# A change to a kernel

A Trainium2 kernel in Tile for eight cores. Each change is traced through the code before it is run; then its result is given, and at the end why.

## The inputs

From the reference program:

~~~python
kernel_name = 'mk_decoder_postln_d1_seqx_r8_27a9ef'
~~~

The reference program's inputs, by name, type and shape, before any split over the cores:

~~~text
x: bfloat16 [32, 128, 128]
ctx_1024: bfloat16 [32, 128, 128]
L0_attn_W_in: bfloat16 [512, 128]
L0_attn_conv_w: bfloat16 [256, 1, 4]
L0_attn_conv_b: bfloat16 [256]
L0_attn_W_x: bfloat16 [96, 256]
L0_attn_W_dt: bfloat16 [256, 64]
L0_attn_b_dt: bfloat16 [256]
L0_attn_A_log: bfloat16 [256, 16]
L0_attn_D_skip: bfloat16 [256]
L0_attn_W_out: bfloat16 [128, 256]
L0_xattn_W_Q: bfloat16 [128, 128]
L0_xattn_W_K: bfloat16 [128, 128]
L0_xattn_W_V: bfloat16 [128, 128]
L0_xattn_W_O: bfloat16 [128, 128]
L0_ffn_w_red: bfloat16 [128, 16]
L0_ffn_wg: bfloat16 [8, 16]
L0_ffn_w1: bfloat16 [8, 128, 512]
L0_ffn_b1: bfloat16 [8, 512]
L0_ffn_w2: bfloat16 [8, 512, 128]
L0_ffn_b2: bfloat16 [8, 128]
~~~

## The kernel

This version passes the check below.

~~~python
from concourse import bass, mybir
from concourse.kernels.custom_comms.mesh import tile_mesh_allgather_device
F32 = mybir.dt.float32
F32R = mybir.dt.float32r
BF = mybir.dt.bfloat16
F16 = mybir.dt.float16
AF = mybir.ActivationFunctionType
OP = mybir.AluOpType
AX = mybir.AxisListType
GROUPS = [list(range(8))]
ALL = ("core_a", "core_b", "hbm")
BIG = float(2 ** 29)
LNEXP = "natural_log_exp_and_others"
def input_shard_spec():
    return {
        "x": (ALL, None, None),
        "ctx_1024": (ALL, None, None),
        "L0_attn_W_dt": (ALL, None),
        "L0_attn_b_dt": (ALL,),
        "L0_attn_A_log": (ALL, None),
        "L0_attn_D_skip": (ALL,),
    }
def kernel(tc, ins, outs):
    nc = tc.nc
    out = outs[0]
    V, S, G, T, SY = nc.vector, nc.scalar, nc.gpsimd, nc.tensor, nc.sync
    def after(a, b):
        tc.add_manual_dep(a.ins, b.ins.name,
                          mybir.DependencyInfo(mybir.DependencyClass.NoSync, mybir.DependencyReason.DATA),
                          reason="order")
    with tc.sbuf_pool(name="sb", bufs=1) as sb:
        def tl(name, shape, dt=F32):
            return sb.tile(shape, dt, name=name)
        pre = S.preload_act_table_set(LNEXP)
        def load(name, shape, src, eng=SY):
            t = tl(name, shape, BF)
            eng.dma_start(out=t[:], in_=src)
            return t
        wd = load("wd", [32, 64], ins["L0_attn_W_dt"][:, :])
        wx = load("wx", [96, 256], ins["L0_attn_W_x"][:, :])
        bdt = tl("bdt", [32, 2], BF)
        V.memset(bdt[:], 0.0)
        SY.dma_start(out=bdt[:, 0:1], in_=ins["L0_attn_b_dt"][:].unsqueeze(1))
        al = load("al", [4, 128], ins["L0_attn_A_log"][:, :].rearrange("(g a) n -> g (a n)", g=4))
        xin = load("xin", [128, 4, 128], ins["x"][:, :, :].rearrange("b t d -> t b d"))
        wz = load("wz", [128, 2, 128], ins["L0_attn_W_in"][256:512, :].rearrange("(c e) d -> e c d", c=2))
        cin = load("cin", [128, 4, 128], ins["ctx_1024"][:, :, :].rearrange("b t d -> t b d"))
        wqkvo = tl("wqkvo", [128, 4, 128], BF)
        for i, n in enumerate("KVQO"):
            SY.dma_start(out=wqkvo[:, i, :], in_=ins["L0_xattn_W_" + n][:, :])
        dsk = load("dsk", [1, 32], ins["L0_attn_D_skip"][:].unsqueeze(0))
        wo_m = load("wo_m", [128, 256], ins["L0_attn_W_out"][:, :])
        wg = load("wg", [8, 16], ins["L0_ffn_wg"][:, :])
        wred = load("wred", [128, 16], ins["L0_ffn_w_red"][:, :])
        rep = tl("rep", [32, 32, 16], BF)
        V.memset(rep[:], 1.0)
        G.affine_select(out=rep[:], in_=rep[:], compare_op=OP.is_equal, fill=0.0, base=0,
                        pattern=[[-1, 32], [0, 16]], channel_multiplier=1)
        rep = rep[:].rearrange("e a n -> e (a n)")
        idb = tl("idb", [128, 128], BF)
        V.memset(idb[:], 1.0)
        G.affine_select(out=idb[:], in_=idb[:], compare_op=OP.is_equal, fill=0.0, base=0,
                        pattern=[[-1, 128]], channel_multiplier=1)
        mask = tl("mask", [128, 4, 32])
        V.memset(mask[:], 1.0)
        G.affine_select(out=mask[:], in_=mask[:], compare_op=OP.is_ge, fill=0.0, base=0,
                        pattern=[[128, 4], [-16, 32]], channel_multiplier=1)
        G.affine_select(out=mask[:], in_=mask[:], compare_op=OP.is_ge, fill=0.0, base=15,
                        pattern=[[-128, 4], [16, 32]], channel_multiplier=-1)
        tio = tl("tio", [128, 128])
        G.iota(tio[:], pattern=[[1, 128]], base=0, channel_multiplier=0,
               allow_small_or_imprecise_dtypes=True)
        e0 = tl("e0", [1, 128], BF)
        V.memset(e0[:], 0.0)
        V.memset(e0[:, 0:1], 1.0)
        eps = tl("eps", [128, 1])
        V.memset(eps[:], 1e-5)
        avg = tl("avg", [128, 128], BF)
        V.memset(avg[:], 1.0 / 128)
        sel = tl("sel", [96, 2, 128])
        V.memset(sel[:], 1.0)
        G.affine_select(out=sel[:].rearrange("r c (a n) -> r c a n", a=8), in_=sel[:].rearrange("r c (a n) -> r c a n", a=8),
                        compare_op=OP.is_equal, fill=0.0, base=-64,
                        pattern=[[-16, 2], [0, 8], [-1, 16]], channel_multiplier=1)
        hm = tl("hm", [128, 8])
        G.memset(hm[:], 1.0)
        G.affine_select(out=hm[:], in_=hm[:], compare_op=OP.is_ge, fill=0.0, base=0,
                        pattern=[[-16, 8]], channel_multiplier=1)
        G.affine_select(out=hm[:], in_=hm[:], compare_op=OP.is_ge, fill=0.0, base=15,
                        pattern=[[16, 8]], channel_multiplier=-1)
        tri = tl("tri", [128, 128])
        G.memset(tri[:], 1.0)
        G.affine_select(out=tri[:], in_=tri[:], compare_op=OP.is_ge, fill=0.0, base=0,
                        pattern=[[1, 128]], channel_multiplier=-1)
        pm_cm = tc.psum_pool(name="pm", bufs=1)
        pm = pm_cm.__enter__()
        TAG = dict(pwd="a", pt="v", pal="c", px="c", pwz="c", pu="a", pq="v", pct="c", pk="c", pwo="a", pv="v", py="c", pbc="c", prt="v", ps20="c", ps21="c", fil2="a", psc="c", pxs0="a", pxs1="v", ph10="c", ph11="c", pyT="a", ptr="a", pyb="v", poa="c", pob="c",
                   p10="a", p11="v", pvq0="c", pvq1="c", psum="a", pvar="v", pcx="c", pg="a", pxt="c", pr="v")
        def bank(name, shape, dt=F32):
            tag = TAG[name]
            return pm.tile(shape, dt, name=name, tag=tag, bufs=2 if tag == "c" else 1)
        def bank2(name, shape, dt=F32):
            return pm.tile(shape, dt, name=name, tag="d", bufs=2)
        EN = mybir.EngineType
        tc_cm = tc.manual_schedule(engines={EN.PE, EN.DVE, EN.Activation, EN.Pool})
        tc_cm.__enter__()
        dl = tl("dl", [64, 2], BF)
        dlf = tl("dlf", [96, 1])
        b1 = tl("b1", [128, 512], BF)
        b2 = tl("b2", [128, 128], BF)
        w1 = tl("w1", [128, 8, 512], BF)
        w2 = tl("w2", [128, 8, 4, 128], BF)
        G.memset(b1[:], 0.0)
        G.memset(b2[:], 0.0)
        SY.dma_start(out=b1[0:8, :], in_=ins["L0_ffn_b1"][:, :])
        SY.dma_start(out=b2[0:8, :], in_=ins["L0_ffn_b2"][:, :])
        pwd = bank("pwd", [64, 512])
        T.matmul(pwd[:], wd[:], rep, start=True, stop=True)
        wdt = tl("wdt", [64, 512], BF)
        S.copy(wdt[:], pwd[:])
        V.tensor_reduce(out=dlf[:], in_=wx[:], axis=AX.X, op=OP.add)
        V.tensor_copy(out=dl[:, 0:1], in_=dlf[0:64, :])
        V.tensor_tensor(out=dl[:, 1:2], in0=dlf[0:64, :], in1=dl[:, 0:1], op=OP.subtract)
        cen = tl("cen", [128, 128], BF)
        V.tensor_scalar(out=cen[:], in0=idb[:], scalar1=-1.0 / 128, scalar2=None, op0=OP.add)
        nid = tl("nid", [128, 128], BF)
        V.tensor_scalar(out=nid[:], in0=idb[:], scalar1=-1.0, scalar2=None, op0=OP.mult)
        id16 = tl("id16", [128, 128], F16)
        V.tensor_copy(out=id16[:], in_=idb[:])
        idf = tl("idf", [128, 128])
        G.tensor_copy(out=idf[:], in_=idb[:])
        pt = bank("pt", [128, 5, 2])
        for g in range(4):
            T.matmul(pt[:, g, :], rep[:, 128 * g:128 * g + 128], bdt[:], start=(g == 0), stop=False,
                     skip_group_check=True)
        for c in range(2):
            T.matmul(pt[:, 4, c:c + 1], sel[:, c, :], dlf[:], start=False, stop=True, skip_group_check=True)
        for g in range(4):
            T.matmul(pt[:, g, :], wdt[:, 128 * g:128 * g + 128], dl[:], start=False, stop=True, skip_group_check=True)
        pal = bank("pal", [128, 4], BF)
        T.transpose(pal[:], al[:], idb[0:4, 0:4])
        ea = tl("ea", [128, 4])
        S.activation(ea[:], pal[:], AF.Exp)
        t4 = tl("t4", [128, 4])
        V.tensor_reduce(out=t4[:], in_=pt[:, 0:4, :], axis=AX.X, op=OP.add)
        tm = tl("tm", [128, 4])
        V.tensor_scalar(out=tm[:], in0=t4[:], scalar1=30.0, scalar2=None, op0=OP.min)
        bc = tl("bc", [128, 2])
        V.tensor_copy(out=bc[:], in_=pt[:, 4, :])
        nea = tl("nea", [128, 4])
        V.tensor_scalar(out=nea[:], in0=ea[:], scalar1=1e30, scalar2=-1.0, op0=OP.min, op1=OP.mult)
        ex = tl("ex", [128, 4])
        S.activation(ex[:], tm[:], AF.Exp)
        l1 = tl("l1", [128, 4])
        S.activation(l1[:], ex[:], AF.Ln, bias=1.0)
        de = tl("de", [128, 4])
        V.tensor_tensor(out=de[:], in0=t4[:], in1=l1[:], op=OP.max)
        aa = tl("aa", [128, 4])
        V.tensor_tensor(out=aa[:], in0=nea[:], in1=de[:], op=OP.mult)
        pw = tl("pw", [128, 4, 128], F16)
        for g in range(4):
            a_p = S.activation(pw[:, g, :], tio[:], AF.Exp, scale=aa[:, g:g + 1])
        bcp = tl("bcp", [128, 1])
        V.tensor_tensor(out=bcp[:], in0=bc[:, 0:1], in1=bc[:, 1:2], op=OP.mult)
        px = bank("px", [128, 512], BF)
        for b in range(4):
            T.transpose(px[:, 128 * b:128 * b + 128], xin[:, b, :], idb[:])
        wv_ = tl("wv_", [128, 4])
        V.tensor_scalar(out=wv_[:], in0=de[:], scalar1=bcp[:], scalar2=None, op0=OP.mult)
        lw = tl("lw", [128, 4, 32])
        V.tensor_tensor(out=lw[:], in0=mask[:], in1=wv_[:].unsqueeze(2).to_broadcast([128, 4, 32]), op=OP.mult)
        lwh = tl("lwh", [128, 4, 32], BF)
        V.tensor_copy(out=lwh[:], in_=lw[:])
        lwl = tl("lwl", [128, 4, 32], BF)
        V.tensor_tensor(out=lwl[:], in0=lw[:], in1=lwh[:], op=OP.subtract)
        pwz = bank("pwz", [128, 2, 128], BF)
        for c in range(2):
            T.transpose(pwz[:, c, :], wz[:, c, :], idb[:])
        xT = tl("xT", [128, 512], BF)
        V.tensor_copy(out=xT[:], in_=px[:])
        wf = bank2("wf", [128, 2, 512])
        def warm(n):
            for k in range(n):
                T.matmul(wf[:, k % 2, 0:128], avg[:], idb[:], start=True, stop=True)
        warm(2)
        pu = bank("pu", [128, 32])
        for g in range(4):
            T.matmul(pu[:], pw[:, g, :], lwh[:, g, :], start=(g == 0), stop=False)
        T.matmul(pu[:], e0[:], dsk[:], start=False, stop=False)
        for g in range(4):
            T.matmul(pu[:], pw[:, g, :], lwl[:, g, :], start=False, stop=(g == 3))
        umine = tl("umine", [128, 32])
        V.tensor_copy(out=umine[:], in_=pu[:])
        wzT = tl("wzT", [128, 2, 128], BF)
        V.tensor_copy(out=wzT[:], in_=pwz[:])
        pct = bank2("pct", [128, 2, 1024], BF)
        for b in range(4):
            T.transpose(pct[:, 0, 128 * b:128 * b + 128], cin[:, b, :], idb[:])
        uall = tl("uall", [128, 8, 32])
        ys = tl("ys", [128, 8, 128], F16)
        G.memset(ys[64:128, 7, :], 0.0)
        rev = tl("rev", [128, 8])
        G.iota(rev[:], pattern=[[-1, 8]], base=8, channel_multiplier=0, allow_small_or_imprecise_dtypes=True)
        sid = tl("sid", [128, 8])
        G.iota(sid[:], pattern=[[128, 8]], base=0, channel_multiplier=1, allow_small_or_imprecise_dtypes=True)
        blk = tl("blk", [128, 7])
        G.iota(blk[:], pattern=[[64, 7]], base=0, channel_multiplier=0, allow_small_or_imprecise_dtypes=True)
        ei = tl("ei", [128, 1])
        G.iota(ei[:], pattern=[[1, 1]], base=0, channel_multiplier=1, allow_small_or_imprecise_dtypes=True)
        lin = tl("lin", [128, 8, 8])
        G.memset(lin[:], 1.0)
        G.affine_select(out=lin[:], in_=lin[:], compare_op=OP.is_ge, fill=0.0, base=0,
                        pattern=[[1, 8], [-1, 8]], channel_multiplier=0)
        trs = tl("trs", [128, 128], BF)
        G.memset(trs[:], 1.0)
        G.affine_select(out=trs[:], in_=trs[:], compare_op=OP.is_ge, fill=0.0, base=-1,
                        pattern=[[1, 128]], channel_multiplier=-1)
        oneb = tl("oneb", [128, 128], BF)
        G.memset(oneb[:], 1.0)
        oh = tl("oh", [128, 5, 8], BF)
        G.memset(oh[:], 0.0)
        c31 = tl("c31", [128, 8], BF)
        G.memset(c31[:], 0.0)
        G.memset(c31[0:1, :], 31.5)
        rg = tl("rg", [128, 4, 2, 9])
        G.memset(rg[:], 0.0)
        tile_mesh_allgather_device(tc, uall[:], umine[:], "R p f -> S p R f", replica_groups=GROUPS)
        vpad = tl("vpad", [128, 4, 8, 128], F16)
        G.memset(vpad[:].bitcast(F32), 0.0)
        ohs = idb[:, 0:8].unsqueeze(2).to_broadcast([128, 8, 64])
        wgf = tl("wgf", [8, 16])
        G.tensor_copy(out=wgf[:], in_=wg[:])
        wsq = tl("wsq", [8, 16])
        G.tensor_tensor(out=wsq[:], in0=wgf[:], in1=wgf[:], op=OP.mult)
        wredf = tl("wredf", [128, 16])
        G.tensor_copy(out=wredf[:], in_=wred[:])
        pz = bank2("pz", [128, 2, 512])
        for c in range(2):
            T.matmul(pz[:, c, :], wzT[:, c, :], xT[:], start=True, stop=True)
        sz = tl("sz", [128, 2, 512])
        a_sz = S.activation(sz[:], pz[:], AF.Silu)
        pq = bank("pq", [128, 3, 128], BF)
        for i in range(3):
            T.transpose(pq[:, i, :], wqkvo[:, i, :], idb[:])
        wqT = tl("wqT", [128, 128], F32R)
        wkT = tl("wkT", [128, 128], BF)
        wvT = tl("wvT", [128, 128], BF)
        cT = tl("cT", [128, 512], BF)
        V.tensor_copy(out=cT[:], in_=pct[:, 0, 0:512])
        V.tensor_copy(out=wkT[:], in_=pq[:, 0, :])
        V.tensor_copy(out=wvT[:], in_=pq[:, 1, :])
        pwo = bank("pwo", [128, 3, 128])
        for c in range(2):
            T.matmul(pwo[:, c, :], wo_m[:, 128 * c:128 * c + 128], cen[:], start=True, stop=True)
        T.matmul(pwo[:, 2, :], wqkvo[:, 3, :], cen[:], start=True, stop=True)
        woc = tl("woc", [128, 3, 128])
        V.tensor_copy(out=woc[:], in_=pwo[:])
        V.tensor_scalar(out=wqT[:], in0=pq[:, 2, :], scalar1=0.25, scalar2=None, op0=OP.mult)
        pkv = bank2("pkv", [128, 2, 512])
        pk = pkv[:, 0, :]
        T.matmul(pk, wkT[:], cT[:], start=True, stop=True)
        kT = tl("kT", [128, 512], F16)
        S.copy(kT[:], pk)
        pre2 = S.preload_act_table_set(LNEXP)
        after(pre2, a_sz)
        pv = pkv[:, 1, :].rearrange("p (b h d) -> p b h d", b=4, h=8)
        py = bank("py", [128, 2, 128])
        for c in range(2):
            T.matmul(py[:, c, :], uall[:, 4 * c:4 * c + 4, :], tri[:], start=True, stop=True)
        p1s = []
        for h in range(2):
            p1 = bank("p1%d" % h, [128, 256])
            T.matmul(p1[:], cen[:], xT[:, 256 * h:256 * h + 256], start=True, stop=False)
            p1s.append(p1)
        for b in range(4):
            T.matmul(pv[:, b, :, :], cT[:, 128 * b:128 * b + 128], wvT[:], start=True, stop=True)
        vd = vpad[:].rearrange("p b h d -> p (b h d)")
        vd = bass.AP(tensor=vd.tensor, offset=vd.offset, ap=[vd.ap[0], [1024, 4], [144, 8], [1, 16]])
        kpad = tl("kpad", [128, 8, 512], F16)
        def vcopy():
            S.copy(vd, pv)
        def kp(E, h):
            E.tensor_scalar(out=kpad[:, h, :], in0=kT[:], scalar1=hm[:, h:h + 1], scalar2=None, op0=OP.mult)
        kp(G, 7)
        kp(G, 6)
        io16 = tl("io16", [128, 960], F16)
        G.iota(io16[:], pattern=[[1, 960]], base=0, channel_multiplier=0, allow_small_or_imprecise_dtypes=True)
        for t in (w1[0:1, 0, 0:1], w2[0:1, 0, 0, 0:1]):
            G.tensor_copy(out=t, in_=uall[0:1, 0, 0:1])
        SY.dma_start(out=w1[:], in_=ins["L0_ffn_w1"][:, :, :].rearrange("e d f -> d e f"))
        SY.dma_start(out=w2[:], in_=ins["L0_ffn_w2"][:, :, :].rearrange("e (p c) d -> p e c d", c=4))
        gT = tl("gT", [128, 2, 2, 2, 128])
        x1 = tl("x1", [128, 512])
        qT = tl("qT", [128, 512], F16)
        for h in range(2):
            for c in range(2):
                V.tensor_tensor(out=gT[:, h, c, :, :],
                                in0=sz[:, c, 256 * h:256 * h + 256].rearrange("p (b t) -> p b t", b=2),
                                in1=py[:, c, :].unsqueeze(1).to_broadcast([128, 2, 128]), op=OP.mult)
            for c in range(2):
                T.matmul(p1s[h][:], woc[:, c, :], gT[:, h, c, :, :], start=False, stop=(c == 1))
        c1r, lnv, rs, sqs, pvq = ([None] * 2 for _ in range(5))
        def sqr(h):
            sqs[h] = tl("sq%d" % h, [128, 256], BF)
            S.activation(sqs[h][:], p1s[h][:], AF.Square)
        def c1c(h):
            c1r[h] = tl("c1r%d" % h, [128, 256], F32R)
            V.tensor_copy(out=c1r[h][:], in_=p1s[h][:])
        def var(h):
            pvq[h] = bank("pvq%d" % h, [128, 2, 256])
            T.matmul(pvq[h][:, 0, :], avg[:], sqs[h][:], start=True, stop=True)
        def qpr(h):
            T.matmul(pvq[h][:, 1, :], wqT[:], c1r[h][:], start=True, stop=True)
        def rstd(h):
            lnv[h] = tl("lnv%d" % h, [128, 256])
            S.activation(lnv[h][:], pvq[h][:, 0, :], AF.Ln, bias=eps[:])
            rs[h] = tl("rs%d" % h, [128, 256])
            S.activation(rs[h][:], lnv[h][:], AF.Exp, scale=-0.5)
        def qx(h):
            hs = slice(256 * h, 256 * h + 256)
            V.tensor_tensor(out=qT[:, hs], in0=pvq[h][:, 1, :], in1=rs[h][:], op=OP.mult)
        p1c = tl("p1c", [128, 512])
        def pcp(h):
            S.copy(p1c[:, 256 * h:256 * h + 256], p1s[h][:])
        def xx(h):
            hs = slice(256 * h, 256 * h + 256)
            G.tensor_tensor(out=x1[:, hs], in0=p1c[:, hs], in1=rs[h][:], op=OP.mult)
        kp(V, 0)
        kp(V, 1)
        sqr(0)
        c1c(0)
        var(0)
        qpr(0)
        kp(V, 2)
        sqr(1)
        c1c(1)
        rstd(0)
        var(1)
        qpr(1)
        kp(V, 3)
        vcopy()
        kp(V, 4)
        kp(V, 5)
        qx(0)
        rstd(1)
        pcp(0)
        pcp(1)
        xx(0)
        xx(1)
        gm = tl("gm", [128, 8])
        wss = tl("wss", [8, 1])
        V.tensor_reduce(out=wss[:], in_=wsq[:], axis=AX.X, op=OP.add)
        wn = tl("wn", [8, 1])
        V.tensor_scalar(out=wn[:], in0=wss[:], scalar1=1e-8, scalar2=None, op0=OP.max)
        wl = tl("wl", [8, 1])
        S.activation(wl[:], wn[:], AF.Ln)
        wr = tl("wr", [8, 1])
        S.activation(wr[:], wl[:], AF.Exp, scale=-0.5)
        wgn = tl("wgn", [8, 16])
        wgT = tl("wgT", [16, 8])
        wrT = tl("wrT", [16, 128])
        def gate1():
            V.tensor_scalar(out=wgn[:], in0=wgf[:], scalar1=wr[:], scalar2=None, op0=OP.mult)
        def gate2():
            prt = bank("prt", [128, 2, 128])
            T.transpose(prt[0:16, 0, 0:8], wgn[:], idf[0:8, 0:8])
            T.transpose(prt[0:16, 1, 0:128], wredf[:], idf[:])
            V.tensor_copy(out=wgT[:], in_=prt[0:16, 0, 0:8])
            V.tensor_copy(out=wrT[:], in_=prt[0:16, 1, 0:128])
            return prt
        def gate3(prt):
            T.matmul(prt[:, 0, 8:16], wrT[:], wgT[:], start=True, stop=True)
        def gate4(prt):
            V.tensor_copy(out=gm[:], in_=prt[:, 0, 8:16])
        x2 = tl("x2", [128, 512])
        x2t = tl("x2t", [128, 4, 128], F16)
        mx = tl("mx", [128, 4])
        lm = tl("lm", [128, 4, 8])
        le = tl("le", [128, 4, 8])
        tt = tl("tt", [128, 4, 8])
        im = tl("im", [128, 4])
        gt = tl("gt", [128, 4, 8])
        ps, ee, at, cx, p2, m1, ls, ri, lnv2, rs2, sq2 = ([None] * 4 for _ in range(11))
        with tc.sbuf_pool(name="sa", bufs=4) as sa:
            def st(name, shape, dt=F32):
                return sa.tile(shape, dt, name=name)
            def bsl(b):
                return slice(128 * b, 128 * b + 128)
            def halves(b):
                return [ps[b][0][:], ps[b][1][:]] if b == 2 else [ps[b][:, 0:4, :], ps[b][:, 4:8, :]]
            def SC(b):
                if b == 2:
                    ps[b] = [bank("ps2%d" % j, [128, 4, 128]) for j in range(2)]
                else:
                    ps[b] = bank2("ps", [128, 8, 128])
                for h in range(8):
                    T.matmul(halves(b)[h // 4][:, h % 4, :], kpad[:, h, bsl(b)], qT[:, bsl(b)], start=(h % 4 == 0),
                             stop=False, skip_group_check=True)
            def MX(b):
                m1[b] = st("m1", [128, 1, 128], BF)
                if b == 2:
                    m2 = st("m2", [128, 2, 128], BF)
                    for j in range(2):
                        V.tensor_reduce(out=m2[:, j, :], in_=ps[b][j][:].rearrange("p h q -> p q h"), axis=AX.X, op=OP.max)
                    V.tensor_tensor(out=m1[b][:, 0, :], in0=m2[:, 0, :], in1=m2[:, 1, :], op=OP.max)
                else:
                    V.tensor_reduce(out=m1[b][:, 0, :], in_=ps[b][:].rearrange("p h q -> p q h"), axis=AX.X, op=OP.max)
            def SUB(b):
                for j in range(2):
                    T.matmul(halves(b)[j], nid[:], m1[b][:].to_broadcast([128, 4, 128]),
                             start=False, stop=True, skip_group_check=True)
            def EX(b):
                ee[b] = st("ee", [128, 8, 128], F16)
                if b == 2:
                    for j in range(2):
                        S.activation(ee[b][:, 4 * j:4 * j + 4, :], ps[b][j][:], AF.Exp)
                else:
                    S.activation(ee[b][:], ps[b][:], AF.Exp)
            def SG(b):
                for h in range(8):
                    T.matmul(psum[:, bsl(b)], id16[:], ee[b][:, h, :], start=(h == 0), stop=(h == 7))
            def LS(b):
                ls[b] = st("ls", [128, 128])
                S.activation(ls[b][:], psum[:, bsl(b)], AF.Ln)
            def RI(b):
                ri[b] = st("ri", [128, 1, 128], F16)
                S.activation(ri[b][:, 0, :], ls[b][:], AF.Exp, scale=-1.0)
            def AT(b):
                at[b] = st("at", [128, 8, 128], F16)
                V.tensor_tensor(out=at[b][:], in0=ee[b][:], in1=ri[b][:].to_broadcast([128, 8, 128]), op=OP.mult)
            def CX(b):
                for h in range(8):
                    T.matmul(cx[b][:, 0, :], vpad[:, b, h, :], at[b][:, h, :], start=(h == 0 and b > 1), stop=(h == 7),
                             skip_group_check=True)
            def CC(b, E=S):
                p2[b] = st("cxs", [128, 128])
                (E.copy if E is S else E.tensor_copy)(p2[b][:], cx[b][:, 0, :])
            def XI(b):
                cx[b] = bank("pcx", [128, 2, 128]) if b < 2 else bank2("pcd", [128, 2, 512])[:, :, 0:128]
                T.matmul(cx[b][:, 1, :], idf[:], x1[:, bsl(b)], start=True, stop=False, skip_group_check=True)
            def PO(b):
                T.matmul(cx[b][:, 1, :], woc[:, 2, :], p2[b][:], start=False, stop=True, skip_group_check=True)
            def SQ(b):
                sq2[b] = st("sq2", [128, 128], BF)
                S.activation(sq2[b][:], cx[b][:, 1, :], AF.Square)
            def PV(b):
                T.matmul(pvar[:, bsl(b)], avg[:], sq2[b][:], start=True, stop=True)
            def LV(b):
                lnv2 = st("lnv2", [128, 256])
                S.activation(lnv2[:], pvar[:, 128 * b:128 * b + 256], AF.Ln, bias=eps[:])
                return lnv2
            def RS(lnv2):
                rs2 = st("rs2", [128, 256])
                S.activation(rs2[:], lnv2[:], AF.Exp, scale=-0.5)
                return rs2
            def X2(b, r):
                V.tensor_tensor(out=x2[:, bsl(b)], in0=cx[b][:, 1, :], in1=r, op=OP.mult)
            def x2v(i):
                return x2[:, 256 * (i // 2):256 * (i // 2) + 256].rearrange("d (p i) -> d i p", i=2)[:, i % 2, :]
            def GL(i):
                T.matmul(plg[:, i, :], x2v(i), gm[:], start=True, stop=True)
            def XT(hf):
                pxt = bank("pxt", [128, 2, 128])
                for i in range(2):
                    T.transpose(pxt[:, i, :], x2v(2 * hf + i), idf[:])
                return pxt
            def XC(hf, pxt):
                S.copy(x2t[:, 2 * hf:2 * hf + 2, :], pxt[:])
            def FIL2(n):
                for k in range(n):
                    T.matmul(ph01[:, k % 2, :], id16[:], ee[3][:, 0:4, :], start=True, stop=True)
            def FIL(n, r):
                for k in range(n):
                    T.matmul(fil[:, k % 2, :], id16[:], r, start=True, stop=True)
            SC(0)
            qx(1)
            SC(1)
            MX(0)
            gate1()
            SC(2)
            MX(1)
            SUB(0)
            EX(0)
            prt = gate2()
            SUB(1)
            EX(1)
            MX(2)
            SC(3)
            psum = bank("psum", [128, 512])
            SG(0)
            gate3(prt)
            LS(0)
            RI(0)
            MX(3)
            gate4(prt)
            SUB(2)
            EX(2)
            SG(1)
            LS(1)
            RI(1)
            AT(0)
            SUB(3)
            EX(3)
            AT(1)
            XI(0)
            XI(1)
            XI(2)
            SG(2)
            CX(0)
            CC(0, V)
            LS(2)
            RI(2)
            SG(3)
            LS(3)
            RI(3)
            AT(2)
            PO(0)
            CX(1)
            XI(3)
            CC(1)
            SQ(0)
            AT(3)
            pvar = bank("pvar", [128, 512])
            PO(1)
            CX(2)
            PV(0)
            CC(2)
            SQ(1)
            CX(3)
            CC(3)
            PO(2)
            PV(1)
            PO(3)
            lv01 = LV(0)
            SQ(2)
            SQ(3)
            r01 = RS(lv01)
            PV(2)
            PV(3)
            X2(0, r01[:, 0:128])
            X2(1, r01[:, 128:256])
            r23 = RS(LV(2))
            fil = bank("fil2", [128, 2, 256])
            FIL(4, ee[3][:, 0:2, :])
            pg = bank("pg", [128, 512])
            plg = pg[:, 0:32].rearrange("p (i e) -> p i e", i=4)
            GL(0)
            GL(1)
            xt0 = XT(0)
            XC(0, xt0)
            X2(2, r23[:, 0:128])
            X2(3, r23[:, 128:256])
            GL(2)
            GL(3)
            V.tensor_reduce(out=mx[:], in_=plg, axis=AX.X, op=OP.max)
            V.tensor_tensor(out=lm[:], in0=plg, in1=mx[:].unsqueeze(2).to_broadcast([128, 4, 8]), op=OP.subtract)
            revb = rev[:].unsqueeze(1).to_broadcast([128, 4, 8])
            V.scalar_tensor_tensor(out=tt[:], in0=lm[:], scalar=0.0, in1=revb, op0=OP.is_ge, op1=OP.mult)
            V.tensor_reduce(out=im[:], in_=tt[:], axis=AX.X, op=OP.max)
            imb = im[:].unsqueeze(2).to_broadcast([128, 4, 8])
            V.tensor_tensor(out=oh[:, 0:4, :], in0=revb, in1=imb, op=OP.is_equal)
            V.tensor_tensor(out=gt[:], in0=revb, in1=imb, op=OP.is_gt)
            xt1 = XT(1)
            a_le = S.activation(le[:], lm[:], AF.Exp)
            XC(1, xt1)
            b1v = b1[:].rearrange("e (p c) -> e p c", c=4)
            ph00 = bank2("ph00", [128, 2, 512])
            ph01 = bank2("ph01", [128, 2, 512])
            def sbias(t, cc):
                for c in range(2):
                    T.matmul(t[:, c, :], b1v[:, :, 2 * cc + c], ohs, start=True, stop=False, skip_group_check=True)
            sbias(ph00, 0)
            FIL2(1)
            pre3 = S.preload_act_table_set("gelu_and_others")
            after(pre3, a_le)
            pr = bank("pr", [128, 512])
            prk = pr[:, 0:40].rearrange("p (i e) -> p i e", i=5)
            T.matmul(pr[:, 32:40], oneb[:], c31[:], start=True, stop=False, skip_group_check=True)
            T.matmul(prk, trs[:], oh[:], start=False, stop=False, skip_group_check=True)
            for i in range(4):
                T.matmul(prk[:, i + 1:5, :], oneb[:], oh[:, i:i + 1, :].to_broadcast([128, 4 - i, 8]),
                         start=False, stop=(i == 3), skip_group_check=True)
            FIL2(3)
            sbias(ph01, 1)
            V.tensor_scalar(out=rg[:, :, 1, 8], in0=im[:], scalar1=128.0, scalar2=-576.0, op0=OP.mult, op1=OP.add)
            su = tl("su", [128, 4])
            V.tensor_reduce(out=su[:], in_=le[:], axis=AX.X, op=OP.add)
            sc = tl("sc", [128, 4])
            V.reciprocal(out=sc[:], in_=su[:])
            sch = tl("sch", [128, 4], F16)
            V.tensor_copy(out=sch[:], in_=sc[:])
            pbc, psc = bank("pbc", [128, 512]), bank("psc", [128, 512])
            for i in range(4):
                T.matmul(psc[:, 128 * i:128 * i + 128], sch[:, i:i + 1].to_broadcast([128, 128]), id16[:],
                         start=True, stop=True)
            scb = tl("scb", [128, 512], F16)
            ncl = tl("ncl", [128, 1, 8])
            V.tensor_scalar(out=ncl[:], in0=prk[:, 4:5, :], scalar1=BIG, scalar2=-BIG, op0=OP.add, op1=OP.add)
            V.tensor_tensor(out=rg[:, :, 0, 0:8], in0=prk[:, 0:4, :], in1=oh[:, 0:4, :], op=OP.mult)
            V.scalar_tensor_tensor(out=rg[:, :, 1, 0:8], in0=ncl[:].to_broadcast([128, 4, 8]), scalar=64.0, in1=gt[:],
                                   op0=OP.max, op1=OP.mult)
            rt = tl("rt", [128, 4, 2])
            V.tensor_reduce(out=rt[:], in_=rg[:], axis=AX.X, op=OP.add)
            ov = tl("ov", [128, 4])
            V.scalar_tensor_tensor(out=ov[:], in0=rt[:, :, 0], scalar=64.0, in1=rt[:, :, 1], op0=OP.is_ge, op1=OP.mult)
            rb = tl("rb", [128, 4])
            V.scalar_tensor_tensor(out=rb[:], in0=im[:], scalar=-64.0, in1=rt[:, :, 0], op0=OP.mult, op1=OP.add)
            slot = tl("slot", [128, 4])
            V.scalar_tensor_tensor(out=slot[:], in0=ov[:], scalar=512.0, in1=rb[:], op0=OP.add, op1=OP.add)
            slh = tl("slh", [128, 4], F16)
            S.copy(slh[:], slot[:])
            S.copy(scb[:], psc[:])
            bc16 = tl("bc16", [128, 512], F16)
            P = tl("P", [128, 4, 960], F16)
            def PP(i, b0, b1_, E=V):
                E.tensor_scalar(out=P[:, i, b0:b1_], in0=io16[:, b0:b1_], scalar1=slot[:, i:i + 1], scalar2=None,
                                op0=OP.is_equal)
            mm = tl("mm", [128, 1, 8])
            G.tensor_scalar(out=mm[:], in0=ncl[:], scalar1=-64.0, scalar2=0.0, op0=OP.add, op1=OP.max)
            cbm = tl("cbm", [128, 8, 8])
            G.tensor_tensor(out=cbm[:], in0=mm[:].to_broadcast([128, 8, 8]), in1=lin[:], op=OP.mult)
            PP(3, 512, 960, G)
            for i in range(4):
                PP(i, 0, 512)
            cb = tl("cb", [128, 1, 8])
            V.tensor_reduce(out=cb[:, 0, :], in_=cbm[:], axis=AX.X, op=OP.add)
            PP(0, 512, 960)
            cm = tl("cm", [128, 7, 8])
            V.tensor_tensor(out=cm[:], in0=cb[:].to_broadcast([128, 7, 8]),
                            in1=blk[:].unsqueeze(2).to_broadcast([128, 7, 8]), op=OP.is_le)
            PP(1, 512, 960)
            be = tl("be", [128, 7])
            V.tensor_reduce(out=be[:], in_=cm[:], axis=AX.X, op=OP.add)
            PP(2, 512, 960)
            bei = tl("bei", [1, 7], mybir.dt.int32)
            V.tensor_scalar(out=bei[:], in0=be[0:1, :], scalar1=7.0, scalar2=512.0, op0=OP.min, op1=OP.mult)
            oh7 = tl("oh7", [128, 7], BF)
            V.tensor_scalar(out=oh7[:], in0=be[:], scalar1=ei[:], scalar2=None, op0=OP.is_equal)
            ohb = oh7[:].unsqueeze(2).to_broadcast([128, 7, 64])
            w1f = w1[:].rearrange("p e f -> p (e f)")
            w2f = w2[:].rearrange("p e c d -> p (e c d)")
            xs = tl("xs", [128, 960], BF)
            h = tl("h", [128, 4, 960], BF)
            ysT = tl("ysT", [128, 512], F16)
            PT = tl("PT", [128, 8, 512], F16)
            px0, px1 = bank("pxs0", [128, 512]), bank("pxs1", [128, 448])
            def gather0(i):
                T.matmul(px0[:], x2t[:, i, :], P[:, i, 0:512], start=(i == 0), stop=(i == 3))
            def gather1(i):
                T.matmul(px1[:], x2t[:, i, :], P[:, i, 512:960], start=(i == 0), stop=(i == 2))
            def up0(t, cc):
                return [lambda c=c, b=b: T.matmul(
                    t[:, c, 64 * b:64 * b + 64], w1f[:, bass.ds(512 * b + 2 * cc + c, 128, 4)],
                    xs[:, 64 * b:64 * b + 64], start=False, stop=True, skip_group_check=True)
                    for c in range(2) for b in range(8)]
            def up1(t, cc, ev):
                return [lambda b=b: T.matmul(
                    t[:, 64 * b:64 * b + 64], w1f[:, bass.ds(ev[b] + cc, 128, 4)],
                    xs[:, 512 + 64 * b:576 + 64 * b], start=False, stop=True, skip_group_check=True)
                    for b in range(7)]
            def dbias(t, cc):
                T.matmul(t, b1v[:, :, cc], ohb, start=True, stop=False, skip_group_check=True)
            def gelu0(t, cc):
                return S.activation(h[:, 2 * cc:2 * cc + 2, 0:512], t[:], AF.Gelu)
            def gelu1(t, cc):
                return S.activation(h[:, cc, 512:960], t, AF.Gelu)
            def down0(pyT, c):
                return [lambda b=b: T.matmul(
                    pyT[:, 64 * b:64 * b + 64], w2[:, b, c, :], h[:, c, 64 * b:64 * b + 64],
                    start=False, stop=(c == 3), skip_group_check=True) for b in range(8)]
            def down1(pys, b, c, ev):
                if c < 0:
                    T.matmul(pys[:, b % 4, :], ohb[:, b, :], b2[:], start=(b % 4 == 0), stop=False,
                             skip_group_check=True)
                else:
                    T.matmul(pys[:, b % 4, :], h[:, c, 512 + 64 * b:576 + 64 * b],
                             w2f[:, bass.ds(ev[b] + 128 * c, 128)], start=False, stop=(c == 3), skip_group_check=True)
            def scatter(i, k, last=False):
                T.matmul(po[i], PT[:, k, 128 * i:128 * i + 128], ys[:, k, :], start=False, stop=last,
                         skip_group_check=True)
            def ptk(k):
                V.scalar_tensor_tensor(out=PT[:, k, :], in0=bc16[:], scalar=sid[:, k:k + 1], in1=scb[:],
                                       op0=OP.is_equal, op1=OP.mult)
            def run(l):
                for f in l:
                    f()
            def mix(a, b):
                n = 0
                for k, f in enumerate(a):
                    f()
                    while n < len(b) * (k + 1) // len(a):
                        b[n]()
                        n += 1
            eq = tl("eq", [128, 2, 512], F16)
            def ptg(k):
                G.tensor_scalar(out=eq[:, k % 2, :], in0=bc16[:], scalar1=sid[:, k:k + 1], scalar2=None,
                                op0=OP.is_equal)
                G.tensor_tensor(out=PT[:, k, :], in0=eq[:, k % 2, :], in1=scb[:], op=OP.mult)
            for i in range(4):
                gather0(i)
            for j in range(2):
                S.copy(xs[:, 256 * j:256 * j + 256], px0[:, 256 * j:256 * j + 256])
            gather1(0)
            gather1(1)
            gather1(3)
            for i in range(4):
                T.matmul(pbc[:, 128 * i:128 * i + 128], slh[:, i:i + 1].to_broadcast([128, 128]), id16[:],
                         start=True, stop=True)
            gather1(2)
            V.tensor_copy(out=xs[:, 512:960], in_=px1[:])
            _, ev = nc.values_load_multi_w_load_instructions(
                bei[:], engines=[EN.PE], min_val=0, max_val=3584,
                skip_runtime_bounds_check_because="clamped to 7 * 512 by the tensor_scalar min above")
            S.copy(bc16[:], pbc[:])
            ph10 = [bank("ph1%d" % c, [128, 448]) for c in range(2)]
            dbias(ph10[0][:], 0)
            mix(up1(ph10[0][:], 0, ev), up0(ph00, 0))
            after(gelu0(ph00, 0), pre3)
            gelu1(ph10[0][:], 0)
            ptg(7)
            ptg(6)
            for k in range(4):
                ptk(k)
            dbias(ph10[1][:], 1)
            mix(up1(ph10[1][:], 1, ev), up0(ph01, 1))
            gelu0(ph01, 1)
            gelu1(ph10[1][:], 1)
            pyT = bank("pyT", [128, 512])
            T.matmul(pyT[:], b2[:], ohs, start=True, stop=False, skip_group_check=True)
            ph12 = bank2("ph12", [128, 2, 512])
            dbias(ph12[:, 0, 0:448], 2)
            mix(up1(ph12[:, 0, 0:448], 2, ev), down0(pyT, 0) + down0(pyT, 1))
            gelu1(ph12[:, 0, 0:448], 2)
            ph13 = bank2("ph13", [128, 2, 512])
            dbias(ph13[:, 0, 0:448], 3)
            mix(up1(ph13[:, 0, 0:448], 3, ev), down0(pyT, 2) + down0(pyT, 3))
            pre4 = gelu1(ph13[:, 0, 0:448], 3)
            p4 = S.preload_act_table_set(LNEXP)
            after(p4, pre4)
            V.tensor_copy(out=ysT[:], in_=pyT[:])
            ptk(4)
            ptk(5)
            pya = bank2("pya", [128, 8, 128])[0:64]
            pyb = bank("pyb", [128, 4, 128])[0:64]
            def down(b, c):
                down1(pyb if b > 3 else pya, b, c, ev)
            for c in range(-1, 2):
                for b in range(7):
                    down(b, c)
            ptr = bank("ptr", [128, 4, 128], F16)
            for k in range(4):
                T.transpose(ptr[:, k, :], ysT[:, 128 * k:128 * k + 128], id16[:])
            V.tensor_copy(out=ys[:, 0:4, :], in_=ptr[:])
            poa = [bank("poa", [128, 2, 128]), bank("pob", [128, 2, 128])]
            po = [poa[i // 2][:, i % 2, :] for i in range(4)]
            for t in range(2):
                T.matmul(poa[t][:], id16[:], x2t[:, 2 * t:2 * t + 2, :], start=True, stop=False, skip_group_check=True)
            for c in (2, 3):
                for b in range(7):
                    down(b, c)
            V.tensor_copy(out=ys[0:64, 4:6, :], in_=pya[:, 0:4:2, :])
            V.tensor_copy(out=ys[64:128, 4:6, :], in_=pya[:, 1:4:2, :])
            S.copy(ys[0:64, 6:8, :], pyb[:, 0:3:2, :])
            S.copy(ys[64:128, 6, :], pyb[:, 1, :])
            for k in range(4):
                for i in range(4):
                    scatter(i, k)
            for t in range(2):
                for i in range(2):
                    for k in (4, 5, 6, 7):
                        scatter(2 * t + i, k, k == 7)
            stt = tl("stt", [128, 4, 6])
            mv = tl("mv", [128, 4, 2])
            lv3 = tl("lv3", [128, 4])
            r3 = tl("r3", [128, 4])
            nm = tl("nm", [128, 4])
            mine = tl("mine", [128, 4, 128], BF)
            for t in range(2):
                I = slice(2 * t, 2 * t + 2)
                for i in (2 * t, 2 * t + 1):
                    V.bn_stats(out=stt[:, i, :], in_=po[i])
                for i in (2 * t, 2 * t + 1):
                    V.bn_aggr(out=mv[:, i, :], in_=stt[:, i, :])
                after(S.activation(lv3[:, I], mv[:, I, 1], AF.Ln, bias=eps[:]), p4)
                S.activation(r3[:, I], lv3[:, I], AF.Exp, scale=-0.5)
            V.scalar_tensor_tensor(out=nm[:, 0:2], in0=mv[:, 0:2, 0], scalar=-1.0, in1=r3[:, 0:2], op0=OP.mult, op1=OP.mult)
            for i in (0, 1):
                S.activation(mine[:, i, :], po[i], AF.Identity, scale=r3[:, i:i + 1], bias=nm[:, i:i + 1])
            for i in (2, 3):
                V.tensor_scalar(out=mine[:, i, :], in0=po[i], scalar1=mv[:, i, 0:1], scalar2=r3[:, i:i + 1],
                                op0=OP.subtract, op1=OP.mult)
        pm_cm.__exit__(None, None, None)
        tc_cm.__exit__(None, None, None)
        every = tl("every", [128, 8, 512], BF)
        tile_mesh_allgather_device(tc, every[:], mine[:].rearrange("p b d -> p (b d)"), "R p f -> S p R f",
                                   replica_groups=GROUPS)
        SY.dma_start(out=out[:, :, :].rearrange("b t d -> (b t d)").rearrange("(r p f) -> p r f", r=16, p=128),
                     in_=every[:].rearrange("p r (h f) -> p (r h) f", h=2))
~~~

## The check

Each version is built for the chip and then run in the instruction-level simulator with its race detector on. The run must end, and the outputs must be finite and agree with the reference within bounds. A version can fail by a data race, a semaphore race, a deadlock, NaN or inf, wrong values, a read of memory that it has not written, or a refusal by the build. The simulator fills memory that was never written with NaN and refuses most reads of bytes that still belong to an earlier tile. Tile gives a tile its slot at its first write; tiles of one tag take their slots in the order in which the code first writes them, while other ready work may be reordered; a deadlock over slots is found when the kernel is built.

## Change 1, to the kernel above

~~~diff
--- before.py
+++ after.py
@@ -1,5 +1,7 @@
 from concourse import bass, mybir
 from concourse.kernels.custom_comms.mesh import tile_mesh_allgather_device
+from concourse.kernels.custom_comms.operand import get_peer_info
+from concourse.libnrt import PhysicalAddress, logical_to_physical_core_id
 F32 = mybir.dt.float32
 F32R = mybir.dt.float32r
 BF = mybir.dt.bfloat16
@@ -791,8 +793,25 @@
                                 op0=OP.subtract, op1=OP.mult)
         pm_cm.__exit__(None, None, None)
         tc_cm.__exit__(None, None, None)
-        every = tl("every", [128, 8, 512], BF)
-        tile_mesh_allgather_device(tc, every[:], mine[:].rearrange("p b d -> p (b d)"), "R p f -> S p R f",
-                                   replica_groups=GROUPS)
-        SY.dma_start(out=out[:, :, :].rearrange("b t d -> (b t d)").rearrange("(r p f) -> p r f", r=16, p=128),
-                     in_=every[:].rearrange("p r (h f) -> p (r h) f", h=2))
+        every = [tl("every%d" % t, [128, 8, 256], BF) for t in range(2)]
+        half = [mine[:, 2 * t:2 * t + 2, :].rearrange("p i d -> p (i d)") for t in range(2)]
+        dst = out[:, :, :].rearrange("b t d -> (b t d)").rearrange("(r h p f) -> h p r f", r=8, h=2, p=128)
+        with tc.collective(replica_groups=GROUPS, shared_outs=[e[:] for e in every], sems=2) as cc:
+            for arm in tc.SwitchCoreId([EN.Pool, EN.SP], n=128):
+                r = arm.logical % 8
+                root = PhysicalAddress.from_phys(logical_to_physical_core_id(arm.logical - r))
+                if r:
+                    to = get_peer_info(arm.pa, root)
+                    for t in range(2):
+                        cc.remote_dma(every[t][:, r, :], half[t], remote_sem=cc.sems[t], pid=to.peer_pid,
+                                      routing_id=to.peer_routing_id, dma_engine_mask=to.peer_dma_mask)
+                    continue
+                cc.wait_entry_barrier(synchronizes=[e[:, 1:8, :] for e in every])
+                for t in range(2):
+                    inc = 0
+                    for q in range(1, 8):
+                        peer = PhysicalAddress.from_phys(logical_to_physical_core_id(arm.logical + q))
+                        inc += get_peer_info(peer, root).peer_dma_mask.bit_count()
+                    cc.wait_inc(cc.sems[t], inc, acquire=[every[t][:, 1:8, :]])
+                    SY.dma_start(out=dst[t][:, 0, :], in_=half[t])
+                    SY.dma_start(out=dst[t][:, 1:8, :], in_=every[t][:, 1:8, :])
~~~

### Trace

1. Hunks in order.
 - Imports: adds `get_peer_info`, `PhysicalAddress` and `logical_to_physical_core_id`. No buffer is touched.
 - `every`: one `[128, 8, 512]` BF tile becomes two tiles, `every0` and `every1`, each `[128, 8, 256]`, in pool `sb`.
 - `half[t]`: a view of `mine[:, 2t:2t+2, :]`, shape `[128, 256]`.
 - `dst`: a view of `out` as `h p r f`.
 - The final mesh allgather becomes `tc.collective` with two semaphores and a per-core switch on Pool and SP. Seven cores send to one root.
 - The output store moves into the root arm: four DMAs there, none elsewhere.

2. Space. The old `every` took 8 * 512 * 2 = 8192 bytes per partition. The new pair takes 2 * 8 * 256 * 2 = 8192. The tile's own growth is zero. Any staging inside the old helper is not printed.

3. Does `half[t]` hold what `dst[t]` expects? `x2v(i)` takes `x2[:, 256*(i//2) : ...]` through `"d (p i) -> d i p"` and picks `i % 2`. Partition p of tile i is therefore local token 256*(i//2) + 2p + i%2.
 - i=0, p=0: token 0. i=1, p=0: token 1. i=2, p=5: token 266. i=3, p=127: token 511.
 - `half[t]` column i'*128 + d at partition p is token 256t + 2p + i', element d. Its flat offset in the core's 65536 elements is t*32768 + p*256 + i'*128 + d.
 - `"(r h p f) -> h p r f"` with r=8, h=2, p=128 gives f = 524288 / (8*2*128) = 256. The offset is r*65536 + h*32768 + p*256 + f, which agrees.
 - The old store used index (r h) over 16 with the same f = 256, so it had the same layout. Each dst run is 512 contiguous bytes.

4. Shapes of the DMAs.
 - Remote: `every[t][:, r, :]` is `[128, 256]` and the source `half[t]` is `[128, 256]`.
 - Root: `dst[t][:, 0, :]` is `[128, 256]` and matches `half[t]`. `dst[t][:, 1:8, :]` is `[128, 7, 256]` and matches `every[t][:, 1:8, :]`.
 - All are BF on the SBUF side. The old store on `SY` took BF into the same `out`, so no cast appears here either. Partition comes from dim 0 in every SBUF pattern.
 - Slot 0 of each `every[t]` is never written. Is it read? The root reads only `1:8` and takes rank 0 from `half[t]`. No unwritten byte is read.

5. The switch arms by hand. `r = arm.logical % 8`.
 - logical 0: r=0, root is core 0. It skips the `if` and waits.
 - logical 1: r=1, root 0. It sends twice into slot 1.
 - logical 4: sends into slot 4. logical 7: sends into slot 7, then `continue`.
 - logical 8 is the next group's root. `arm.logical - r` gives 8 for 9 to 15. The last arm is 127, with root 120.
 - Slots 1 to 7 are disjoint, so no two senders meet on bytes.

6. Semaphore counts. The sender passes `dma_engine_mask=to.peer_dma_mask` with `to = get_peer_info(arm.pa, root)`. The root adds `get_peer_info(peer, root).peer_dma_mask.bit_count()` for q = 1..7, where `peer` is core `arm.logical + q`.
 - Argument order is the same, and core q's `arm.pa` is that same physical core, so the sum has the same seven masks.
 - `inc` is reset for each t. Each t has its own `cc.sems[t]`, so half 1's early completions cannot fill half 0's count. The Trainium skill, "DMA: Bandwidth & Descriptors", says each participating engine's last descriptor posts +1 after its data, and warns about two DMAs sharing one semaphore. Within one `sems[t]` seven DMAs share the count, but the wait asks for their full total, so no subset can meet it.
 - That a remote DMA posts exactly one per mask bit lies in the unseen method; the expression only makes sense under that rule.

7. Order of the sources. `mine` tiles 0 and 1 are written by `S.activation`, tiles 2 and 3 by `V.tensor_scalar`. `half[t]` is a view of `mine`, so `remote_dma` and `SY.dma_start` are ordinary readers for dependency tracking. On the root, `acquire=[every[t][:, 1:8, :]]` names exactly the bytes that the following store reads. This closes the read side.

8. Does a sender write before the root's tile is free? `every` is made after pool `sa` closes, in pool `sb`. A sender arm has only `cc.remote_dma` and then `continue`; the explicit `cc.wait_entry_barrier(...)` is in the root arm alone. A barrier waited on only by the receiver would not hold a sender.
 - Two readings remain. Either `remote_dma` waits for the peers' ready signals itself, and the root, having no send, must wait explicitly; or the senders are unguarded and this is a race.
 - `shared_outs=[...]` given at entry, and `synchronizes=[e[:, 1:8, :] ...]` naming precisely the bytes that arrive on the root, favour the first reading. The deciding lines of the collective are not printed, so this stays open rather than proved.

9. Does anything hang? The root waits for seven sends per half, and each of the seven arms issues both unconditionally. No sender waits on root data. Entry signals are needed from all cores, and all enter `tc.collective`. No cycle is printed.

10. Transposes against remote writes. The Trainium skill, "Debugging Trainium Hangs", puts a hang on crossbar DMA transposes in flight with remote writes. This kernel's transposes are `T.transpose` on the tensor engine, so the condition is absent.

11. Who writes `out` on the other seven cores? Nobody: ranks 1 to 7 reach `continue` before any `SY.dma_start`. Previously every core stored the full output.
 - If the check compares each core's own copy, seven copies hold never-written bytes, which the simulator fills with NaN. If it takes the group's result from the first core, the output is complete: 2 halves * 8 slots * 128 * 256 = 524288 elements.
 - The inputs are declared sharded and nothing printed says how `out` is collected. The root's two stores per half cover r = 0 and r = 1..7 without overlap, so the root's copy is full.

12. Neighbours. `mine` is last touched before `tc_cm.__exit__`, so the collective is outside the manual schedule, as the old helper call was. The first allgather on `uall` is untouched. The engines in the switch are Pool and SP. The only explicit compute-queue user there is `SY`, on SP, which is in the list.

13. Weighing. Layout, slots, counts, bytes and the semaphore split all close. The riskiest new access is the remote write into `every[t][:, r, :]`; on its reading side it is closed by `cc.wait_inc(cc.sems[t], inc, acquire=[every[t][:, 1:8, :]])`. Nothing printed shows a certain fault, so the forecast is a pass with moderate confidence.

Verdict before the run: it passes the check (chance of passing: 62 in 100).

### Result

The version passed the check.

## Why change 1 passed

A near version read memory that it had not written, or went out of bounds:

~~~text
concourse.bass_interp.WorkerFailure: Worker process crashed during simulation: 2 (exit code 1), 3 (exit code 1), 4 (exit code 1), 5 (exit code 1), 6 (exit code 1), 7 (exit code 1), 8 (exit code 1)
Worker 2 raised RuntimeError: Attempt to read data for sbuf tensor every0_966 (id: 167) accessed memory that's partially uninitialized
(The other workers' errors are in this exception's `raised`, and on stderr.)
~~~

From that version to this one (the hunks that bear on the fault; 2 others are left out):

~~~diff
--- before.py
+++ after.py
@@ -788,12 +788,15 @@
             V.scalar_tensor_tensor(out=nm[:, 0:2], in0=mv[:, 0:2, 0], scalar=-1.0, in1=r3[:, 0:2], op0=OP.mult, op1=OP.mult)
             for i in (0, 1):
-                S.activation(every[0][:, 0, i, :], po[i], AF.Identity, scale=r3[:, i:i + 1], bias=nm[:, i:i + 1])
+                S.activation(mine[:, i, :], po[i], AF.Identity, scale=r3[:, i:i + 1], bias=nm[:, i:i + 1])
             for i in (2, 3):
-                V.tensor_scalar(out=every[1][:, 0, i - 2, :], in0=po[i], scalar1=mv[:, i, 0:1], scalar2=r3[:, i:i + 1],
+                V.tensor_scalar(out=mine[:, i, :], in0=po[i], scalar1=mv[:, i, 0:1], scalar2=r3[:, i:i + 1],
                                 op0=OP.subtract, op1=OP.mult)
         pm_cm.__exit__(None, None, None)
         tc_cm.__exit__(None, None, None)
+        every = [tl("every%d" % t, [128, 8, 256], BF) for t in range(2)]
+        half = [mine[:, 2 * t:2 * t + 2, :].rearrange("p i d -> p (i d)") for t in range(2)]
+        dst = out[:, :, :].rearrange("b t d -> (b t d)").rearrange("(r h p f) -> h p r f", r=8, h=2, p=128)
         with tc.collective(replica_groups=GROUPS, shared_outs=[e[:] for e in every], sems=2) as cc:
-            for arm in tc.SwitchCoreId([EN.Pool], n=128):
+            for arm in tc.SwitchCoreId([EN.Pool, EN.SP], n=128):
                 r = arm.logical % 8
                 root = PhysicalAddress.from_phys(logical_to_physical_core_id(arm.logical - r))
@@ -801,15 +804,14 @@
                     to = get_peer_info(arm.pa, root)
                     for t in range(2):
-                        cc.remote_dma(every[t][:, r, :, :], every[t][:, 0, :, :], remote_sem=cc.sems[t], pid=to.peer_pid,
+                        cc.remote_dma(every[t][:, r, :], half[t], remote_sem=cc.sems[t], pid=to.peer_pid,
                                       routing_id=to.peer_routing_id, dma_engine_mask=to.peer_dma_mask)
-                else:
-                    cc.wait_entry_barrier(synchronizes=[e[:, 1:8, :, :] for e in every])
-                    for t in range(2):
-                        inc = 0
-                        for q in range(1, 8):
-                            peer = PhysicalAddress.from_phys(logical_to_physical_core_id(arm.logical + q))
-                            inc += get_peer_info(peer, root).peer_dma_mask.bit_count()
-                        cc.wait_inc(cc.sems[t], inc, acquire=[every[t][:, 1:8, :, :]])
-        dst = out[:, :, :].rearrange("b t d -> (b t d)").rearrange("(r h p f) -> h p r f", r=8, h=2, p=128)
-        for t in range(2):
-            SY.dma_start(out=dst[t], in_=every[t][:].rearrange("p r i d -> p r (i d)"))
+                    continue
+                cc.wait_entry_barrier(synchronizes=[e[:, 1:8, :] for e in every])
+                for t in range(2):
+                    inc = 0
+                    for q in range(1, 8):
+                        peer = PhysicalAddress.from_phys(logical_to_physical_core_id(arm.logical + q))
+                        inc += get_peer_info(peer, root).peer_dma_mask.bit_count()
+                    cc.wait_inc(cc.sems[t], inc, acquire=[every[t][:, 1:8, :]])
+                    SY.dma_start(out=dst[t][:, 0, :], in_=half[t])
+                    SY.dma_start(out=dst[t][:, 1:8, :], in_=every[t][:, 1:8, :])
~~~

The easiest place to break was the store. Only the group's root receives slots 1 to 7: ranks 1 to 7 send `half[t]` into `every[t][:, r, :]` on the root and hold nothing in their own `every`.

The near version stored after the switch, on every core, with `SY.dma_start(out=dst[t], in_=every[t][:]...)`. There a non-root core had written only slot 0 of each tile, `every[0][:, 0, i, :]` and `every[1][:, 0, i - 2, :]`. The message fits exactly: workers 2 to 8, seven of the eight, fail, and worker 2 reads `every0_966` as "partially uninitialized". Worker 1, likely the root, is absent. At the join, an arm that announced a smaller count is padded up to the largest, which can order such a read but puts no bytes there.

Here `continue` ends ranks 1 to 7 before any store. The root reads slot 0's share from `half[t]`, and `every[t][:, 1:8, :]` in its own arm. `acquire=[every[t][:, 1:8, :]]` makes that store wait for the root's count. Here `wait_inc` itself holds no engine; it is the acquired buffer that delays the reader. The count sums the same seven masks the senders use, one semaphore per half. `EN.SP` in the switch list lets the SP store sit inside the arm.

The rule comes from the message: the simulator refuses most reads that cover bytes never written, this store's among them.

The trace in hindsight. The forecast was right. Steps 4 and 11 decided it: the root reads only `1:8` plus `half[t]`, and ranks 1 to 7 reach `continue` before any `SY.dma_start`. Step 12 is false in two wordings: `mine` is last written before `tc_cm.__exit__`, but the sends and the root's store still read it afterwards; and `SY` is the SP DMA queue, not a compute queue. Neither slip touches the forecast.

Step 8 left open whether a send waits for the root's readiness, and step 11 whether the other cores' outputs are compared. Both rested on lines not printed. The passing run reported no race and needed no output from ranks 1 to 7, which settles both for this check, though not for a chip. Step 6 rested on an unseen method for one increment per mask bit. Step 13 ranked the remote write as riskiest; the near run shows that the reader of `every` on non-root cores was the sharper risk.

To carry over. When an allgather becomes a gather to one root, check for each rank which slots of the receive buffer it really gets, and that every read of the others sits in the root's arm behind the acquired count.
